# A change to a kernel

A Trainium2 kernel in raw Bass for eight cores. Each change is traced through the code before it is run; then its result is given, and at the end why.

## The inputs

The reference program's inputs, by name, type and shape, before any split over the cores:

~~~text
L0_attn_a_x: float32 [4, 512, 256]
L0_attn_a_qkv_w: float32 [16, 48]
L0_attn_a_conv_w0: float32 [8, 1, 3, 3]
L0_attn_a_conv_b0: float32 [8]
L0_attn_a_conv_w1: float32 [8, 1, 3, 3]
L0_attn_a_conv_b1: float32 [8]
L0_attn_a_proj_w: float32 [16, 16]
L0_attn_a_proj_b: float32 [16]
L0_attn_a_ln_w: float32 [16]
L0_attn_a_ln_b: float32 [16]
L0_attn_b_w_qkv: float32 [768, 256]
L0_attn_b_b_qkv: float32 [768]
L0_ffn_gate_W_packed: int32 [2048, 128]
L0_ffn_gate_scales: float32 [2048, 8]
L0_ffn_up_W_packed: int32 [2048, 128]
L0_ffn_up_scales: float32 [2048, 8]
L0_ffn_down_W_packed: int32 [256, 1024]
L0_ffn_down_scales: float32 [256, 64]
~~~

## The kernel

This version passes the check below. Parts that the changes do not touch are left out, as marked.

~~~python
from collections import namedtuple
from contextlib import ExitStack
import numpy as np
import concourse.bass as bass
from concourse import mybir
P = 128
CORES = 8
PAIR = 2
ROWS, D = 512, 256
RT = ROWS // P
OWN = ROWS // PAIR
QT = OWN // P
GRP = 32
OGRP = GRP // PAIR
KT = D // P
CH = 16
HCH = CH // 2
WIN = 8
HALVES = D // (WIN * CH)
WG = RT * HALVES
BLK = WIN * HCH
F = 2048
NCH = F // P
QB = 32
NH, HD = 16, 16
HG = P // HD
OW = 2 * HD + 1
CHUNK = 6
PR = 3
EPS = 1e-5
ROOT_BITS, ROOT_LINE, ROOT_CUBE, ROOT_LAST = 0x5F202000, 1.6808161, 0.70257502, 0.375
NEG = -1e30
X_EXP = 11
W_EXP = 12
I_EXP = -8
WB_EXP = 6
MAX_EXP = 8
MQK, MKQ = 2 * P, P // PAIR
C_ID = 0
C_MQK = C_ID + P
C_MKQ = C_MQK + MQK
C_COS = C_MKQ + MKQ
C_SIN = C_COS + ROWS
C_ALL = C_SIN + ROWS
QK_STRIP = {1: (0, 512), 0: (512, 256)}
KQ_STRIP = {3: (0, 64), 0: (64, 256), 1: (320, 192), 2: (512, 128)}
STRIPS = 640
PAD = MKQ
SIDE = PAD + STRIPS // 2
KEYS_OF = ({0: (0, P), 1: (1, 0)}, {0: (0, 2 * P), 1: (1, P), 2: (1, 2 * P), 3: (0, 0)})
PICKED = 4
MATRICES = ("gate", "up", "down")
QUARTERS = 4
PIECE = F // QUARTERS
PIECES = ((0, 0), (1, 0), (2, 0), (0, 1), (1, 1), (2, 1), (0, 2), (1, 2), (2, 2), (0, 3), (1, 3), (2, 3))
READY = {piece: n + 1 for n, piece in enumerate(PIECES)}
EARLY = 3
SIGNALS = """
# ... lines 59 to 72 left out
LASTING = """
x_taken x_rows_in attn_b_weights_in a_back0 a_back1 codes_in0 codes_in1 codes_in2 codes_decoded weight_f32_ready weight_hi_ready weight_lo_ready x_out_stored
""".split() + [f"scales_in{n}" for n in range(len(PIECES))]
ROW_SIGNALS = "var_ready rstd_ready xn_ready xt_ready xt_evacuated xt_lo_ready dve_chain".split()
FEED_SIGNALS = ROW_SIGNALS + """
# ... lines 78 to 80 left out
def program(nc, x, x_rows, a_qkv_blocks, a_shifted_blocks, a_proj_blocks, a_taps, a_conv_bias, a_proj_w, a_rows,
# ... lines 82 to 85 left out
    ALU = mybir.AluOpType
    ACT = mybir.ActivationFunctionType
    AX = mybir.AxisListType
    ctx = ExitStack()
    with ctx:
        def sb(name, shape, dt=f32):
            return ctx.enter_context(nc.sbuf_tensor(name, shape, dt))
        s = {}
        for name in SIGNALS + LASTING:
            s[name] = ctx.enter_context(nc.semaphore(name))
        shared = s
        def signals_of(stage, names):
            own = {name: ctx.enter_context(nc.semaphore(f"{name}_{stage}")) for name in names}
            return {**shared, **own}
# ... lines 100 to 104 left out
        cos_t = con[:, C_COS:C_COS + ROWS]
        sin_t = con[:, C_SIN:C_SIN + ROWS]
# ... lines 107 to 121 left out
        wb_hi = sb("wb_hi", [P, KT, 5, NH * HD], f16)
        wb_lo = sb("wb_lo", [P, KT, 5, NH * HD], f16)
# ... lines 124 to 143 left out
        xh, xl = (row_memory[:, (6 + n) * ROWS:(7 + n) * ROWS].bitcast(f16).rearrange("p (k r) -> p k r", k=KT)
                  for n in range(2))
# ... lines 146 to 149 left out
        PRODUCTS = 2 * WG * WIN * WIN * HCH
        CODES_AT = PRODUCTS
        QKV_AT = CODES_AT + 3 * F + 3 * F // 4
        TEMPS_AT = QKV_AT + 2 * F
# ... lines 154 to 169 left out
        banks = ctx.enter_context(nc.psum_tensor("banks", [P, 8, 512], f32))
        def bank(i, n=1):
            return banks[:, i:i + n, :].rearrange("p a b -> p (a b)")
        def chain(eng, sem):
            count = [0]
            def link(ins):
                count[0] += 1
                ins.then_inc(sem, 1)
                eng.wait_ge(sem, count[0])
            return link
        def ln_gather(s, dve, link, tiles):
            for j in tiles:
                ins = nc.vector.bn_aggr(mv[:, j, :], stats[:, j, :])
            link(ins)
            here = slice(tiles[0], tiles[-1] + 1)
            nc.vector.tensor_scalar(veps[:, here], mv[:, here, 1], EPS, 2.0 ** (-2 * X_EXP), ALU.add, ALU.mult
                                    ).then_inc(s["var_ready"], 1)
        def end_stats(dve, link, n):
            for j in range(n * QT, (n + 1) * QT):
                dve.wait_ge(first_feed["f_done"], j + 1)
                ins = nc.vector.bn_stats(stats[:, j, :], X[:, j, :])
            link(ins)
            ln_gather(second_rows, dve, link, range(n * QT, (n + 1) * QT))
        def ln_root(s, pool, tiles, n=0):
            pool.wait_ge(s["var_ready"], n + 1)
            here = slice(tiles[0], tiles[-1] + 1)
            nc.gpsimd.tensor_tensor(rstd[:, here], veps[:, here], half_neg[:, here], ALU.pow).then_inc(s["rstd_ready"], 1)
        def ln_apply(s, dve, src, tiles, n=0):
            dve.wait_ge(s["rstd_ready"], n + 1)
            for j in tiles:
                nc.vector.tensor_scalar(xn[:, j, :], src[:, j, :], mv[:, j, 0:1], rstd[:, j:j + 1],
                                        ALU.subtract, ALU.mult).then_inc(s["xn_ready"], 1)
        def keep_clock(o, count):
            for _ in range(count):
                nc.tensor.matmul(o, w_hi[0][:, F - P:F], w_hi[0][:, F - ROWS:F], start=True, stop=True)
        def turned_bank(n, kt):
            return bank((6, 4)[n] + kt)
        def transpose_rows(s, pe, columns, tiles, n=0):
            for j in tiles:
                pe.wait_ge(s["xn_ready"], j + 1)
                for kt in range(KT):
                    ins = nc.tensor.transpose(turned_bank(n, kt)[:, j * P:(j + 1) * P], columns(xn[:, j, :], kt), ident)
            ins.then_inc(s["xt_ready"], 1)
# ... lines 213 to 228 left out
        R = 3
# ... lines 230 to 233 left out
        LAG = 2
# ... lines 235 to 253 left out
        def wb_piece(w, n):
            return w.rearrange("p k n -> p (k n)")[:, n * D * KT:(n + 1) * D * KT]
        wb_parts = [w[:].rearrange("p k w n -> p k (w n)") for w in (wb_hi, wb_lo)]
        def window_view(t, br, which=None):
            v = t[:, :, which, :] if which is not None else t.rearrange("p a b c -> p a (b c)")
            v = v.rearrange("p a (b c) -> p a b c", c=HCH)
            return v if br == 0 else v.rearrange("p a b c -> p b a c")
        def by_channel(br, g):
            if br:
                return tuple(qk_cols[:, w, g] for w in range(2))
            return tuple(qkv_rows[:, g, w, :].rearrange("p (c t) -> p c t", t=WIN) for w in range(2))
        def by_token(br, which):
            if br:
                return v_cols[:, :, which, :].rearrange("p a (t c) -> p t a c", c=HCH)
            return qkv_rows[:, :, 2 + which, :].rearrange("p g (t c) -> p g t c", c=HCH)
        BYTE_LOW = 0x0F0F0F0F
        FLOAT_BITS = -0x71FF7200
# ... lines 271 to 283 left out
        def decode_values(dve, n):
            m, c2 = PIECES[n]
            dve.wait_ge(s["codes_decoded"], n + 1)
            dve.wait_ge(s[f"scales_in{n}"], 16)
            if n >= 2:
                dve.wait_ge(s["weight_lo_ready"], n - 1)
            g = scale[m][:, c2 * PIECE:(c2 + 1) * PIECE].unsqueeze(1).broadcast_to([P, 2, PIECE])
            nc.vector.scalar_tensor_tensor(wf[n % 2][:].rearrange("p (e n) -> p e n", e=2), mag[n % 2][:],
                                           rpow2[:, m:m + 1], g, ALU.mult, ALU.mult
                                           ).then_inc(s["weight_f32_ready"], 1)
        def piece_of(w, n):
            m, c2 = PIECES[n]
            if m < 2:
                return w[m][:].rearrange("p (k f) -> p k f", k=KT)[:, :, c2 * PIECE:(c2 + 1) * PIECE]
            return w[m][:, 2 * c2 * PIECE:2 * (c2 + 1) * PIECE].rearrange("p (c e h) -> p e c h", e=2, h=D)
        def values_of(n):
            o = wf[n % 2][:].rearrange("p (e n) -> p e n", e=2)
            return o if PIECES[n][0] < 2 else o.rearrange("p e (c h) -> p e c h", h=D)
        def weight_hi(act, n):
            act.wait_ge(s["weight_f32_ready"], n + 1)
            nc.scalar.activation(piece_of(w_hi, n), values_of(n), ACT.Copy).then_inc(s["weight_hi_ready"], 1)
        def weight_lo(dve, n):
            dve.wait_ge(s["weight_hi_ready"], n + 1)
            nc.vector.tensor_tensor(piece_of(w_lo, n), values_of(n), piece_of(w_hi, n), ALU.subtract
                                    ).then_inc(s["weight_lo_ready"], 1)
        LATE_AT = dict(zip((0, 1, 3, 4, 5, 7, 8, 9, 11), range(EARLY, len(PIECES))))
        WB_AT, WB_PIECES = NCH - 6, 5
        HALVED = {0: (0, 1, 2, 3), 3: (1, 2, 3)}
        def halved_by(stage, n):
            return sum(len(HALVED.get(t, ())) for t in range(stage)) + HALVED[stage].index(n) + 1
        def halve(dve, stage):
            for n in HALVED[stage]:
                dve.wait_ge(s["a_product"], WG * stage + 2 * n + 2)
                lower, upper = (prod[stage % 2][:, x * HCH // 2:(x + 1) * HCH // 2, 2 * n:2 * n + 2].rearrange(
                    "p c g b -> p c (g b)") for x in range(2))
                nc.vector.tensor_tensor(lower, lower, upper, ALU.add).then_inc(s["a_halved"], 1)
# ... lines 320 to 339 left out
        def second_half(t, f, m):
            return t[BLK:].rearrange("p f (i a r) -> p f a i r", a=WIN, r=4)[:, f, 4 * m:4 * m + 4]
        def second_turned(f, m):
            return bank(6 + m)[BLK:].rearrange("p (a f i r) -> p f a i r", f=2, i=16, r=4)[:, f]
        def add_attention(dve, n):
            dve.wait_ge(s["x_rows_in"], 16)
            dve.wait_ge(s[f"a_back{n}"], 16 * QT)
            for j in range(n * QT, (n + 1) * QT):
                nc.vector.tensor_tensor(X[:, j], X[:, j], a_back[:, j], ALU.add).then_inc(s["x_taken"], 1)
        def prepare():
            def sync(sp):
                def load_scale(n):
                    m, c2 = PIECES[n]
                    cols = slice(c2 * PIECE, (c2 + 1) * PIECE)
                    sc = (gate_scale_t, up_scale_t, down_scale_t)[m]
                    sp.dma_start(scale[m][:, cols], sc[:, cols].unsqueeze(1).broadcast_to(
                        [D // QB, QB // 2, PIECE])).then_inc(s[f"scales_in{n}"], 16)
                def attn_a(dst, src):
                    sp.dma_start(dst, src).then_inc(s["attn_a_weights_in"], 16)
                for j in range(RT):
                    sp.dma_start(X[:, j], x[0, j * P:(j + 1) * P]).then_inc(s[f"a_x_in{j}"], 16)
# ... lines 361 to 383 left out
                for j in range(RT):
                    dst = scratch[:, j * P * CH:(j + 1) * P * CH].rearrange("c (p w) -> p c w", w=CH)
                    sp.wait_ge(s["a_tok_ready"], j + 1)
                    sp.dma_start(dst, t4[:, j]).then_inc(s[f"a_stored{j // QT}"], 16)
                for o in range(PAIR):
                    sp.wait_ge(s[f"a_stored{o}"], 16 * QT)
                    for t in range(QT):
                        sp.dma_start(a_back[:, QT * o + t],
                                     back[t * CH // QT:(t + 1) * CH // QT, o * OGRP:(o + 1) * OGRP]
                                     ).then_inc(s[f"a_back{o}"], 16)
            def gpsimd(pool):
                nc.gpsimd.memset(half_neg[:], -0.5).then_inc(s["constants_set"], 1)
                nc.gpsimd.memset(zeros[:], 0.0).then_inc(s["constants_set"], 1)
                nc.gpsimd.memset(ones[:], 1.0).then_inc(s["constants_set"], 1)
                nc.gpsimd.memset(two_rows[:], 0.0).then_inc(s["constants_set"], 1)
                pool.wait_ge(s["constants_set"], 4)
                for n in (0, GRP):
                    nc.gpsimd.memset(two_rows[n:n + 1], 1.0).then_inc(s["constants_set"], 1)
                pool.wait_ge(s["constants_set"], 6)
                for n in range(2):
                    pool.wait_ge(s["a_var_ready"], n + 1)
                    here = slice(n * QT, (n + 1) * QT)
                    nc.gpsimd.tensor_tensor(a_rstd[:, here], a_veps[:, here], half_neg[:, here], ALU.pow
                                            ).then_inc(s["a_rstd_ready"], 1)
                pool.wait_ge(s["weight_f32_ready"], 1)
                pool.wait_ge(s["attn_a_weights_in"], 16 * 5)
                xt3 = xna[:].rearrange("p j (t c) -> p (j t) c", c=CH)
                nc.gpsimd.tensor_tensor(xt3, xt3, lb.unsqueeze(1).broadcast_to([P, RT * CH, CH]), ALU.add
                                        ).then_inc(s["a_xn_biased"], 1)
# ... lines 413 to 574 left out
            def vector(dve):
                link = chain(dve, s["dve_chain_a"])
                nc.vector.memset(w_hi[0][:, F - ROWS:F], 0.0).then_inc(s["clock_words_set"], 1)
                def taps_of(br, tap):
                    return conv[:, br, tap, :].unsqueeze(1).broadcast_to([P, WIN, HCH])
# ... lines 580 to 610 left out
                def scale_max_own():
                    dve.wait_ge(s["scale_max_turned"], 1)
                    link(nc.vector.tensor_reduce(smax_own[:], bank(4)[0:3, 0:P], AX.X, ALU.max))
                    nc.vector.tensor_scalar(smax_diag[:], ident[0:3, 0:3], smax_own[:, 0:1], None, ALU.mult
                                            ).then_inc(s["scale_max_spread"], 1)
                def take_projected():
                    dve.wait_ge(s["conv_bias_projected"], 1)
                    nc.vector.tensor_tensor(pb_, pb_, bank(5)[:, 0:CH], ALU.add).then_inc(s["conv_bias_taken"], 1)
                    dve.wait_ge(s["scale_max_all"], 1)
                    nc.vector.tensor_scalar(gmax[:], bank(4)[:, P:P + 3], 1e-30, None, ALU.max
                                            ).then_inc(s["scale_max_taken"], 1)
                def centre_projection():
# ... lines 623 to 631 left out
                    for n, row in enumerate((pb_, pb_w[:])):
                        link(nc.vector.tensor_copy(bias_parts[:, n], row))
                        nc.vector.tensor_tensor(bias_parts[GRP:GRP + 1, n], row[GRP:GRP + 1], bias_parts[GRP:GRP + 1, n],
                                                ALU.subtract).then_inc(s["a_bias_ready"], 1)
                def scale_powers():
                    dve.wait_ge(s["scale_max_taken"], 1)
                    link(nc.vector.tensor_scalar(pow2[:].bitcast(i32), gmax[:].bitcast(i32), 0x7F800000, None,
                                                 ALU.bitwise_and))
                    link(nc.vector.reciprocal(rpow2[:], pow2[:]))
                    link(nc.vector.tensor_scalar(rpow2[:], rpow2[:], 2.0 ** (W_EXP + 14), None, ALU.mult))
                def softmax(br):
                    s64 = score[br][:].rearrange("p g i j -> p (g i) j")
                    S = bank(br).rearrange("p (w j) -> p w j", j=WIN)
                    dve.wait_ge(s["a_summed"], 4 * (br + 1))
                    link(nc.vector.tensor_reduce(smx[br][:], S, AX.X, ALU.max))
                    nc.vector.tensor_tensor(s64, S, smx[br][:].unsqueeze(2).broadcast_to([P, WG * WIN, WIN]),
                                            ALU.subtract).then_inc(s["a_score_shifted"], 1)
                def probabilities(br):
                    s64 = score[br][:].rearrange("p g i j -> p (g i) j")
                    r = rsum[br][:].rearrange("p g i -> p (g i)")
                    dve.wait_ge(s["a_exp_ready"], br + 1)
                    link(nc.vector.tensor_reduce(r, s64, AX.X, ALU.add))
                    link(nc.vector.reciprocal(r, r))
                    nc.vector.tensor_tensor(s64, s64, r.unsqueeze(2).broadcast_to([P, WG * WIN, WIN]), ALU.mult
                                            ).then_inc(s["a_prob_ready"], 1)
                    dve.wait_ge(s["a_prob_ready"], br + 1)
# ... lines 658 to 679 left out
                TH = RT * CH // 2
                full = [P, TH, CH]
                def half_of(t, m):
                    return t[:, m * RT * D // 2:(m + 1) * RT * D // 2].rearrange("p (t c) -> p t c", c=CH)
# ... lines 684 to 726 left out
        def gate_bank(i):
            return bank((0, 1, 6)[i % 3])
        def up_bank(i):
            return bank((2, 3, 7)[i % 3])
        def feed_forward(last):
# ... lines 732 to 735 left out
            G = ROWS // rows
            NST = NCH // G
            per_bank = tiles // 2
            def down_tile(j):
                return bank(4 + j // per_bank)[:, j % per_bank * D:(j % per_bank + 1) * D]
            def sync(sp):
                if not last:
                    sp.wait_ge(s["a_summed"], 16)
                    sp.dma_start(wb32, b_qkv_t.rearrange("(k p) w n -> p k (w n)", p=P)
                                 ).then_inc(s["b_weights_f32_in"], 16)
                if last:
                    sp.wait_ge(s["f_done"], tiles)
                    sp.dma_start(out.rearrange("(j p) w -> p j w", p=P), xn[:, 0:tiles]
                                 ).then_inc(s["x_out_stored"], 16)
                    sp.wait_ge(s["x_out_stored"], 16)
            def gpsimd(pool):
                for n, these in enumerate(parts):
                    ln_root(s, pool, these, n)
            def scalar(act):
# ... lines 755 to 757 left out
                for n, these in enumerate(parts):
                    act.wait_ge(s["xt_ready"], n + 1)
                    cols = slice(these[0] * P, (these[-1] + 1) * P)
                    for kt in range(KT):
                        nc.scalar.copy(xh[:, kt, cols], turned_bank(n, kt)[:, cols]).then_inc(s["xt_evacuated"], 1)
                def gelu(i):
                    act.wait_ge(s["gate_ready"], i + 1)
                    if i >= 2:
                        act.wait_ge(s["inter_ready"], i - 1)
                    nc.scalar.activation(gl[i % 2], gate_bank(i), ACT.Gelu_apprx_tanh, scale=c_ge[:, 0:1]
                                         ).then_inc(s["gelu_ready"], 1)
                def inter_hi(i):
                    act.wait_ge(s["inter_ready"], i + 1)
                    if i >= R:
                        act.wait_ge(s["down_used"], i - R + 1)
                    nc.scalar.copy(ih[i % R], inter[i % R]).then_inc(s["inter_hi_ready"], 1)
# ... lines 774 to 785 left out
            def tensor(pe):
# ... lines 787 to 792 left out
                def even_and_odd(r, kt):
                    return r.rearrange("p (m k) -> p k m", k=KT)[:, kt]
                transpose_rows(s, pe, even_and_odd, parts[0])
                keep_clock(bank(0), 1)
                def hidden(m, i, o, part=None):
                    cols = slice(0, rows) if part is None else slice(part[0] * P, (part[-1] + 1) * P)
                    for g in range(G):
# ... lines 800 to 856 left out
            def vector(dve):
                link = chain(dve, s["dve_chain"])
                def row_stats(these):
                    for j in these:
                        dve.wait_ge(s["x_taken"], j + 1)
                        ins = nc.vector.bn_stats(stats[:, j, :], X[:, j, :])
                    link(ins)
                def low_parts(n):
                    cols = slice(parts[n][0] * P, (parts[n][-1] + 1) * P)
                    for kt in range(KT):
                        dve.wait_ge(s["xt_evacuated"], KT * n + kt + 1)
                        nc.vector.tensor_tensor(xl[:, kt, cols], turned_bank(n, kt)[:, cols], xh[:, kt, cols],
                                                ALU.subtract).then_inc(s["xt_lo_ready"], 1)
                if last:
                    ln_gather(s, dve, link, parts[0])
# ... lines 872 to 888 left out
                def inter_lo(i):
                    dve.wait_ge(s["inter_hi_ready"], i + 1)
                    if i >= R:
                        dve.wait_ge(s["down_used"], i - R + 1)
                    nc.vector.tensor_tensor(il[i % R], inter[i % R], ih[i % R], ALU.subtract
                                            ).then_inc(s["inter_lo_ready"], 1)
# ... lines 895 to 916 left out
                def rows_end(j):
                    dve.wait_ge(s["down_finished"], j // per_bank + 1)
                    nc.vector.scalar_tensor_tensor((xn if last else X)[:, j], down_tile(j), c_dn[:, 0:1], X[:, j],
                                                   ALU.mult, ALU.add).then_inc(s["f_done"], 1)
# ... lines 921 to 929 left out
        va = part([P, RT, NH, OW + 1], f16)
        qf = part([P, 4, ROWS])
        rsin = part([P, 4, ROWS])
        rh = part([P, 4, ROWS], f16)
        rl = part([P, 4, ROWS], f16)
        def turn_bank(t, swap):
            if t == 3:
                return bank(5)[:, swap * OWN:(swap + 1) * OWN]
            return bank((0, 2, 6)[t] + swap)
        def turn_of(t):
            return t // 2, (0, 1, 1, 0)[t]
        def wide(which):
            return ROWS if which else OWN
        def by_core(v):
            return v.rearrange("p (o c k) -> p o c k", o=PAIR, k=OGRP)
        def in_order(v):
            return v.rearrange("p (c o k) -> p o c k", o=PAIR, k=OGRP)
        def own_rows(v):
            return v.rearrange("p (c o k) -> p o c k", o=PAIR, k=OGRP)[:, 0]
        vf = part([P, RT, NH, HD])
        pt = [part([P, 2, STRIPS // 2]) for _ in range(PR)]
        padded = part([P, 2 * PR, 2, SIDE], f16)
        ph_w, pl_w = ([padded[:, x * PR + n] for n in range(PR)] for x in range(2))
        ph, pl = ([w[:, :, PAD:] for w in ws] for ws in (ph_w, pl_w))
        nmax = sb("nmax", [P, NH * QT])
        mxh = sb("mxh", [2 * QT, 2, 2, P], f16)
        rec = sb("rec", [P, QT, CHUNK])
        osc = sb("osc", [P, QT, CHUNK, HD])
        ring = 2
        steps = NH + 2
        AHEAD = 5
        PAIRED = 4
        SHARED = 3
        halves = [range(QT), range(QT, RT)]
        PICK_ORDER = ((0, 0), (1, 0), (1, 1), (1, 2), (1, 3), (0, 2))
        def pick_bank(which, n):
            return bank(n) if which else bank(4 + n // 2)
        def max_bank(q):
            return bank(2) if q else bank(4)
        def score_base(n):
            return ring * (n % 2) if n < PAIRED else 0
        def out_bank(c):
            return bank((6, 7, 3)[c])[:, 0:QT * CHUNK * OW].rearrange("p (j n c) -> p j n c", j=QT, c=OW)
        def column_bank():
            return bank(4, 2)
        def attention_b():
            s = second_rows
            def sync(sp):
                sp.wait_ge(first_feed["down_finished"], 2)
                sp.dma_start(ks[64:67], ring_rows[0:3]).then_inc(s["b_max_row_in"], 16)
                sp.dma_start(qs[64:65], ring_rows[3:4, :, 0:OWN]).then_inc(s["b_max_row_in"], 16)
                def spill_out(t):
                    g, which = turn_of(t)
                    first = (PICKED, HG)[g]
                    rows = slice(HD * first % P, P)
                    for lo, src, ready in ((0, rh, "b_hi_ready"), (1, rl, "b_lo_ready")):
                        sp.wait_ge(s[ready], t + 1)
                        sp.dma_start(spill[which, first:HG * (g + 1), lo, :, 0:wide(which)],
                                     src[rows, t, 0:wide(which)]).then_inc(s[f"b_spilled{t}"], 16)
                def stack(t):
# ... lines 990 to 994 left out
                    dst = (qs, ks)[which]
                    sp.dma_start(dst[0:2 * HD, heads, :], both).then_inc(stacked, 16)
                    if which:
                        sp.dma_start(dst[2 * HD:4 * HD, heads, :], both).then_inc(stacked, 16)
                    else:
                        for c, lo in ((2, 1), (3, 0)):
# ... lines 1001 to 1007 left out
                def max_row(q):
                    max_in = s[f"b_max_in{q % 2}"]
                    if q >= 2:
                        sp.wait_ge(max_in, 32 * (q // 2))
                    for lo in range(2):
                        sp.wait_ge(s["b_max_lo"] if lo else s["b_max_hi"], q + 1)
                        sp.dma_start(qs[65 + lo:66 + lo, 2 * q:2 * q + 2, :].rearrange(
                            "o n (t r) -> o (n t) r", r=P), mxh[:, q % 2, lo, :]).then_inc(max_in, 16)
                spill_out(2)
                max_row(0)
                spill_out(3)
                stack(2)
                max_row(1)
                stack(3)
                for q in range(2, NH // 2):
                    max_row(q)
            def gpsimd(pool):
                for n in range(2):
                    ln_root(s, pool, halves[n], n)
                nc.gpsimd.memset(va[:, :, :, 2 * HD:2 * HD + 1], 1.0).then_inc(s["b_heads_set"], 1)
                nc.gpsimd.memset(padded[:, :, :, 0:PAD].rearrange("p n s c -> p (n s) c"), 0.0
                                 ).then_inc(s["b_pads_set"], 1)
                pool.wait_ge(s["b_heads_set"], 1)
                pool.wait_ge(s["b_pads_set"], 1)
                for t in range(4):
                    w = wide(turn_of(t)[1])
                    pool.wait_ge(s["b_hi_ready"], t + 1)
                    nc.gpsimd.tensor_tensor(rl[:, t, 0:w], qf[:, t, 0:w], rh[:, t, 0:w], ALU.subtract
                                            ).then_inc(s["b_lo_ready"], 1)
                for n in range(NH):
                    if n == 2:
                        pool.wait_ge(s["b_vhi_ready"], 1)
                        nc.gpsimd.tensor_tensor(va[:, :, :, HD:2 * HD], vf, va[:, :, :, 0:HD], ALU.subtract
                                                ).then_inc(s["b_vlo_ready"], 1)
                    pool.wait_ge(s["b_phi_ready"], n + 1)
                    if n >= PR:
                        pool.wait_ge(s["b_av_done"], n - PR + 1)
                    mine = slice(0, 1 if n >= NH - SHARED else 2)
                    nc.gpsimd.tensor_tensor(pl[n % PR][:, mine], pt[n % PR][:, mine], ph[n % PR][:, mine], ALU.subtract
                                            ).then_inc(s["b_plo_ready"], 1)
            def scalar(act):
# ... lines 1049 to 1054 left out
                def parts_hi(t):
                    w = wide(turn_of(t)[1])
                    act.wait_ge(s["b_rope_ready"], t + 1)
                    nc.scalar.copy(rh[:, t, 0:w], qf[:, t, 0:w]).then_inc(s["b_hi_ready"], 1)
                def max_hi(q):
                    act.wait_ge(s["b_max_t_ready"], q + 1)
                    if q >= 2:
                        act.wait_ge(s[f"b_max_in{q % 2}"], 32 * (q // 2))
                    nc.scalar.activation(mxh[:, q % 2, 0, :], max_bank(q)[0:2 * QT, 0:P], ACT.Copy,
                                         scale=2.0 ** -MAX_EXP).then_inc(s["b_max_hi"], 1)
                parts_hi(0)
                parts_hi(1)
                for k, (which, n) in enumerate(PICK_ORDER):
# ... lines 1068 to 1070 left out
                    dst = ks[0:4 * HD, n] if which else qs[0:4 * HD, n:n + 2].rearrange("p n r -> p (n r)")
                    nc.scalar.copy(dst, pick_bank(which, n)[0:4 * HD]).then_inc(s["b_picked_out"], 1)
                max_hi(0)
                parts_hi(3)
                def probabilities(n):
                    act.wait_ge(s["b_kq_ready"], n + 1)
                    if n >= PR:
                        act.wait_ge(s["b_plo_ready"], n - PR + 1)
                    nc.scalar.activation(pt[n % PR].rearrange("p s c -> p (s c)"), column_bank()[:, 0:STRIPS], ACT.Exp,
                                         scale=float(HD) ** -0.5).then_inc(s["b_exp_ready"], 1)
                def probabilities_hi(n):
                    act.wait_ge(s["b_exp_ready"], n + 1)
                    if n >= PR:
                        act.wait_ge(s["b_av_done"], n - PR + 1)
                    nc.scalar.copy(ph[n % PR], pt[n % PR]).then_inc(s["b_phi_ready"], 1)
# ... lines 1086 to 1090 left out
                act.wait_ge(s["b_v_out"], 1)
                act.wait_ge(s["b_heads_set"], 1)
                nc.scalar.copy(va[:, :, :, 0:HD], vf).then_inc(s["b_vhi_ready"], 1)
                for n in range(2, NH):
                    if n % 2 == 0 and n // 2 + 1 < NH // 2:
# ... lines 1096 to 1098 left out
            def tensor(pe):
                def by_half(r, kt):
                    return r[:, kt * P:(kt + 1) * P]
                keep_clock(bank(0), 4)
                transpose_rows(s, pe, by_half, halves[0])
                keep_clock(bank(0), 1)
                def three(o, left, right, half=None):
                    n = 0
                    for a, b_, ready in ((0, 0, "xt_evacuated"), (1, 0, None), (0, 1, "xt_lo_ready")):
                        for kt in range(KT):
                            if half is not None and ready:
                                pe.wait_ge(s[ready], KT * half + kt + 1)
                            ins = nc.tensor.matmul(o, left(a, kt), right(b_, kt),
                                                   start=n == 0, stop=n == 3 * KT - 1)
                            n += 1
                    return ins
                def project(t, swaps=(0, 1)):
                    g, which = turn_of(t)
                    for swap in swaps:
                        three(turn_bank(t, swap)[:, 0:wide(which)],
                              lambda a, kt: (wb_hi, wb_lo)[a][:, kt, 2 * which + swap, g * P:(g + 1) * P],
                              lambda a, kt: (xh, xl)[a][:, kt, :] if which else own_rows((xh, xl)[a][:, kt, :]),
                              half=t if t < 2 and swap == 0 else None).then_inc(s["b_qk_projected"], 1)
                project(0)
                transpose_rows(s, pe, by_half, halves[1], 1)
                project(1)
                project(2)
                def project_values(j):
                    three(bank(6 + j // 2)[:, (j % 2) * D:(j % 2 + 1) * D],
                          lambda a, kt: (xh, xl)[a][:, kt, j * P:(j + 1) * P],
                          lambda a, kt: (wb_hi, wb_lo)[a][:, kt, 4, :]).then_inc(s["b_v_ready"], 1)
                for k, (which, n) in enumerate(PICK_ORDER):
                    pe.wait_ge(s["b_rope_sum"], 4 if which and n >= 2 else 2)
                    w = wide(which)
                    for m in range(1 if which else 2):
                        for lo, (src, ready) in enumerate(((rh, "b_hi_ready"), (rl, "b_lo_ready"))):
                            pe.wait_ge(s[ready], 1 + which)
                            ins = nc.tensor.matmul(pick_bank(which, n)[0:4 * HD, m * w:(m + 1) * w],
                                                   picks[:, n + m, which, lo, :], src[:, which, 0:w],
                                                   start=lo == 0, stop=lo == 1)
                    ins.then_inc(s["b_picked"], 1)
                def row_scores(n):
                    if n < PICKED:
                        pe.wait_ge(s["b_picked_out"], (3, 5, 6, 6)[n])
                    if n == PICKED:
                        pe.wait_ge(s["b_stacked0"], 16 * 5)
                    if n == HG:
                        pe.wait_ge(s["b_stacked1"], 16 * 5)
                    S = bank(score_base(n), ring)
                    for k, (t, (o, w)) in enumerate(QK_STRIP.items()):
                        if n >= 2:
                            pe.wait_ge(s["b_max_taken"], QT * (n - 1 if n > PAIRED else n - 2) + k + 1)
                        nc.tensor.matmul(S[:, o:o + w], qs[0:65, n, t * P:(t + 1) * P], ks[0:65, n, 0:w],
                                         start=True, stop=False, skip_group_check=True)
                        nc.tensor.matmul(S[:, o + w - MQK:o + w], eye_bf, mask_qk,
                                         start=False, stop=True, skip_group_check=True
                                         ).then_inc(s["b_qk_ready"], 1)
                def max_turn(q):
                    pe.wait_ge(s["b_max_taken"], 2 * QT * (q + 1))
                    if q >= 2:
                        pe.wait_ge(s["b_max_lo"], q)
                    nc.tensor.transpose(max_bank(q)[0:2 * QT, 0:P],
                                        nmax[:, 2 * QT * q:2 * QT * (q + 1)], ident
                                        ).then_inc(s["b_max_t_ready"], 1)
                def column_scores(n):
                    if n:
                        pe.wait_ge(s["b_exp_ready"], n)
                    S = column_bank()
# ... lines 1167 to 1175 left out
                def values(n):
                    if n == 0:
                        pe.wait_ge(s["b_v_out"], 1)
                        pe.wait_ge(s["b_vlo_ready"], 1)
                        pe.wait_ge(s["b_pads_set"], 1)
                    pe.wait_ge(s["b_plo_ready"], n + 1)
                    if n >= NH - SHARED:
                        pe.wait_ge(s["b_plo_shared"], n - (NH - SHARED) + 1)
                    for j in range(QT):
                        o = out_bank(n // CHUNK)[:, j, n % CHUNK]
                        for t, (side, at) in KEYS_OF[j].items():
                            for x, part_ in enumerate((ph_w, pl_w)):
                                ins = nc.tensor.matmul(o, part_[n % PR][:, side, at:at + P], va[:, t, n, 0:OW],
                                                       start=t == 0 and x == 0,
                                                       stop=t == len(KEYS_OF[j]) - 1 and x == 1)
                    ins.then_inc(s["b_av_done"], 1)
                pe.wait_ge(s["b_max_row_in"], 32)
                row_scores(0)
                row_scores(1)
                pe.wait_ge(s["b_picked_out"], len(PICK_ORDER))
                project(3)
                max_turn(0)
                row_scores(2)
                row_scores(3)
                pe.wait_ge(s["b_rope_sum"], 6)
                project_values(0)
                project_values(1)
                row_scores(4)
                pe.wait_ge(s["b_rope_sum"], 8)
                column_scores(0)
                project_values(2)
                max_turn(1)
                column_scores(1)
                row_scores(5)
                project_values(3)
                row_scores(6)
                keep_clock(bank(3), 3)
                max_turn(2)
                keep_clock(bank(3), 4)
                column_scores(2)
# ... lines 1216 to 1220 left out
                for n in range(4, steps):
                    if n % 2 == 0 and n < NH - 2:
                        keep_clock(bank(3), 1)
                    if n % 2 == 0 and n // 2 + 1 < NH // 2:
                        max_turn(n // 2 + 1)
                    if n < NH:
                        column_scores(n)
# ... lines 1228 to 1231 left out
            def vector(dve):
                link = chain(dve, s["dve_chain"])
                def low_parts(n):
                    for kt in range(KT):
                        dve.wait_ge(s["xt_evacuated"], KT * n + kt + 1)
                        nc.vector.tensor_tensor(in_order(xl[:, kt, :])[:, n], by_core(turned_bank(n, kt))[:, n],
                                                in_order(xh[:, kt, :])[:, n], ALU.subtract
                                                ).then_inc(s["xt_lo_ready"], 1)
                ln_apply(s, dve, X, halves[0], 0)
                end_stats(dve, link, 1)
                low_parts(0)
                ln_apply(s, dve, X, halves[1], 1)
                low_parts(1)
                dve.wait_ge(s["tables_in"], 16)
                def rope_sums(t):
                    g, which = turn_of(t)
                    w = wide(which)
                    for swap, (dst, table) in enumerate(((qf, cos_t), (rsin, sin_t))):
                        dve.wait_ge(s["b_qk_projected"], 2 * t + swap + 1)
                        o, src, tab = dst[:, t, 0:w], turn_bank(t, swap)[:, 0:w], table
                        if not which:
                            tab = own_rows(table)
                            o, src = (v.rearrange("p (c k) -> p c k", k=OGRP) for v in (o, src))
                        nc.vector.scalar_tensor_tensor(o, src, bqk[:, which, swap, g:g + 1], tab,
                                                       ALU.add, ALU.mult).then_inc(s["b_rope_sum"], 1)
                def rope_add(t):
                    w = wide(turn_of(t)[1])
                    dve.wait_ge(s["b_rope_sum"], 2 * t + 2)
                    nc.vector.tensor_tensor(qf[:, t, 0:w], qf[:, t, 0:w], rsin[:, t, 0:w], ALU.add
                                            ).then_inc(s["b_rope_ready"], 1)
                def values_out(tiles):
                    for j in tiles:
                        dve.wait_ge(s["b_v_ready"], 2 * (j // 2) + 2)
                        ins = nc.vector.scalar_tensor_tensor(
                            vf[:, j],
                            bank(6 + j // 2)[:, (j % 2) * D:(j % 2 + 1) * D].rearrange(
                                "p (n c) -> p n c", c=HD), 2.0 ** -(X_EXP + WB_EXP), bv[:], ALU.mult, ALU.add)
                    if tiles[-1] == RT - 1:
                        ins.then_inc(s["b_v_out"], 1)
                for t in range(3):
                    rope_sums(t)
                    rope_add(t)
                def maxima(n):
                    for k, (t, (o, w)) in enumerate(QK_STRIP.items()):
                        dve.wait_ge(s["b_qk_ready"], QT * n + k + 1)
                        nc.vector.tensor_reduce(nmax[:, QT * n + t:QT * n + t + 1],
                                                bank(score_base(n), ring)[:, o:o + w], AX.X, ALU.max,
                                                negate=True).then_inc(s["b_max_taken"], 1)
                def max_lo(q):
                    dve.wait_ge(s["b_max_hi"], q + 1)
                    if q >= 2:
                        dve.wait_ge(s[f"b_max_in{q % 2}"], 32 * (q // 2))
                    nc.vector.scalar_tensor_tensor(mxh[:, q % 2, 1, :], max_bank(q)[0:2 * QT, 0:P], 2.0 ** -MAX_EXP,
                                                   mxh[:, q % 2, 0, :], ALU.mult, ALU.subtract
                                                   ).then_inc(s["b_max_lo"], 1)
                def rows_out(c):
                    size = min(CHUNK, NH - c * CHUNK)
                    dve.wait_ge(s["b_av_done"], c * CHUNK + size)
                    T = out_bank(c)[:, :, 0:size]
                    r, o = rec[:, :, 0:size], osc[:, :, 0:size]
                    link(nc.vector.reciprocal(r, T[:, :, :, 2 * HD]))
                    for j in range(QT):
                        ins = nc.vector.tensor_reduce(o[:, j], T[:, j, :, 0:2 * HD].rearrange(
                            "p n (x c) -> p n c x", x=2), AX.X, ALU.add)
                    link(ins)
                    link(nc.vector.tensor_tensor(o, o, r.unsqueeze(3).broadcast_to([P, QT, size, HD]), ALU.mult))
                    xo = X[:, 0:QT, c * CHUNK * HD:(c * CHUNK + size) * HD].rearrange("p j (n c) -> p j n c", c=HD)
                    link(nc.vector.tensor_tensor(xo, xo, o, ALU.add))
                maxima(0)
                maxima(1)
                dve.wait_ge(s["b_qk_projected"], 8)
                rope_sums(3)
                max_lo(0)
                rope_add(3)
                maxima(2)
                maxima(3)
                maxima(4)
                values_out(range(2))
                max_lo(1)
                maxima(5)
                values_out(range(2, RT))
                maxima(6)
                for n in range(2, NH - 2):
                    if n % 2 == 0:
                        max_lo(n // 2 + 1)
                    if n + AHEAD < NH:
                        maxima(n + AHEAD)
                rows_out(0)
                rows_out(1)
                for n in range(NH - SHARED, NH):
# ... lines 1322 to 1324 left out
                    nc.vector.tensor_tensor(pl[n % PR][:, mine], pt[n % PR][:, mine], ph[n % PR][:, mine],
                                            ALU.subtract).then_inc(s["b_plo_shared"], 1)
                rows_out(2)
                for j in range(QT):
# ... lines 1329 to 1333 left out
        with nc.Block() as block:
            @block.sync
            def _(sp):
                attention_1.sync(sp)
                feed_1.sync(sp)
                attention_2.sync(sp)
                feed_2.sync(sp)
            @block.gpsimd
            def _(pool):
                attention_1.gpsimd(pool)
                feed_1.gpsimd(pool)
                attention_2.gpsimd(pool)
                feed_2.gpsimd(pool)
            @block.scalar
            def _(act):
                attention_1.scalar(act)
                feed_1.scalar(act)
                attention_2.scalar(act)
                feed_2.scalar(act)
            @block.tensor
            def _(pe):
                attention_1.tensor(pe)
                feed_1.tensor(pe)
                attention_2.tensor(pe)
                feed_2.tensor(pe)
            @block.vector
            def _(dve):
                attention_1.vector(dve)
                feed_1.vector(dve)
                attention_2.vector(dve)
                feed_2.vector(dve)
def shape_constants(half):
    c = np.zeros((P, C_ALL), np.float32)
    i = np.arange(P)
# ... lines 1368 to 1382 left out
def head_picks():
    picks = np.zeros((P, PICKED, 2, 2, 4, HD), np.float16)
    d = np.arange(HD)
    for n in range(PICKED):
        for which, order in enumerate(((0, 1, 1, 0), (0, 1, 0, 1))):
            for c, lo in enumerate(order):
                picks[HD * n + d, n, which, lo, c, d] = 1
    return picks.reshape(P, -1)
def kernel(**inputs):
# ... lines 1392 to 1420 left out
    both = np.stack([bias[:, :, 0:2], np.roll(bias[:, :, 0:2], HD // 2, -1)])
# ... lines 1422 to 1426 left out
    def by_chunk(t):
        return t.T.reshape(-1, NCH // 2, P, 2).swapaxes(2, 3).reshape(-1, F)
    def by_pair(t, rows):
        return t.T.reshape(NCH // 2, rows, D).swapaxes(0, 1).reshape(rows, F)
    def low_bytes(t):
        t = np.ascontiguousarray(t.reshape(P, QUARTERS, 2, PIECE // 2).swapaxes(2, 3)).reshape(P, F)
        return np.ascontiguousarray(t.view(np.uint8).reshape(P, F, t.dtype.itemsize)[:, :, 0])
# ... lines 1434 to 1439 left out
    for core in range(CORES):
        b, half = divmod(core, PAIR)
# ... lines 1442 to 1449 left out
    aps = [nc.dram_tensor(f"in_{n}", v.shape, mybir.dt.from_np(v.dtype), kind="ExternalInput").ap()
           for n, v in per_core[0].items()]
    scratch = nc.dram_tensor("scratch", (CH, ROWS * CH), mybir.dt.float32, kind="Internal").ap()
    spill = nc.dram_tensor("spill", (2, NH, 2, HD, ROWS), mybir.dt.float16, kind="Internal").ap()
    out = nc.dram_tensor("out_dram", (OWN, D), mybir.dt.float32, kind="ExternalOutput").ap()
# ... lines 1455 to 1461 left out
~~~

## The check

Each version is built for the chip and then run in the instruction-level simulator with its race detector on. The run must end, and the outputs must be finite and agree with the reference within bounds. A version can fail by a data race, a semaphore race, a deadlock, NaN or inf, wrong values, a read of memory that it has not written, or a refusal by the build. The simulator fills memory that was never written with NaN and refuses most reads of bytes that still belong to an earlier tile.

## Change 1, to the kernel above

~~~diff
--- before.py
+++ after.py
@@ -967,7 +967,7 @@
         def max_bank(q):
             return bank(2) if q else bank(4)
         def score_base(n):
-            return ring * (n % 2) if n < PAIRED else 0
+            return (6, 0, 2)[n] if n < 3 else 0
         def out_bank(c):
             return bank((6, 7, 3)[c])[:, 0:QT * CHUNK * OW].rearrange("p (j n c) -> p j n c", j=QT, c=OW)
         def column_bank():
@@ -1024,12 +1024,13 @@
             def gpsimd(pool):
                 for n in range(2):
                     ln_root(s, pool, halves[n], n)
-                nc.gpsimd.memset(va[:, :, :, 2 * HD:2 * HD + 1], 1.0).then_inc(s["b_heads_set"], 1)
-                nc.gpsimd.memset(padded[:, :, :, 0:PAD].rearrange("p n s c -> p (n s) c"), 0.0
-                                 ).then_inc(s["b_pads_set"], 1)
-                pool.wait_ge(s["b_heads_set"], 1)
-                pool.wait_ge(s["b_pads_set"], 1)
-                for t in range(4):
+                for t in (0, 2, 3):
+                    if t == 2:
+                        nc.gpsimd.memset(va[:, :, :, 2 * HD:2 * HD + 1], 1.0).then_inc(s["b_heads_set"], 1)
+                        nc.gpsimd.memset(padded[:, :, :, 0:PAD].rearrange("p n s c -> p (n s) c"), 0.0
+                                         ).then_inc(s["b_pads_set"], 1)
+                        pool.wait_ge(s["b_heads_set"], 1)
+                        pool.wait_ge(s["b_pads_set"], 1)
                     w = wide(turn_of(t)[1])
                     pool.wait_ge(s["b_hi_ready"], t + 1)
                     nc.gpsimd.tensor_tensor(rl[:, t, 0:w], qf[:, t, 0:w], rh[:, t, 0:w], ALU.subtract
@@ -1118,16 +1119,25 @@
                         three(turn_bank(t, swap)[:, 0:wide(which)],
                               lambda a, kt: (wb_hi, wb_lo)[a][:, kt, 2 * which + swap, g * P:(g + 1) * P],
                               lambda a, kt: (xh, xl)[a][:, kt, :] if which else own_rows((xh, xl)[a][:, kt, :]),
-                              half=t if t < 2 and swap == 0 else None).then_inc(s["b_qk_projected"], 1)
+                              half=0 if t == swap == 0 else None).then_inc(s["b_qk_projected"], 1)
+                def project_keys(half):
+                    for swap in range(2):
+                        ins = three(in_order(turn_bank(1, swap))[:, half],
+                                    lambda a, kt: (wb_hi, wb_lo)[a][:, kt, 2 + swap, 0:P],
+                                    lambda a, kt: in_order((xh, xl)[a][:, kt, :])[:, half],
+                                    half=half if swap == 0 else None)
+                        if half:
+                            ins.then_inc(s["b_qk_projected"], 1)
                 project(0)
+                project_keys(0)
                 transpose_rows(s, pe, by_half, halves[1], 1)
-                project(1)
+                project_keys(1)
                 project(2)
                 def project_values(j):
                     three(bank(6 + j // 2)[:, (j % 2) * D:(j % 2 + 1) * D],
                           lambda a, kt: (xh, xl)[a][:, kt, j * P:(j + 1) * P],
                           lambda a, kt: (wb_hi, wb_lo)[a][:, kt, 4, :]).then_inc(s["b_v_ready"], 1)
-                for k, (which, n) in enumerate(PICK_ORDER):
+                def pick(which, n):
                     pe.wait_ge(s["b_rope_sum"], 4 if which and n >= 2 else 2)
                     w = wide(which)
                     for m in range(1 if which else 2):
@@ -1139,7 +1149,9 @@
                     ins.then_inc(s["b_picked"], 1)
                 def row_scores(n):
                     if n < PICKED:
-                        pe.wait_ge(s["b_picked_out"], (3, 5, 6, 6)[n])
+                        pe.wait_ge(s["b_picked_out"], (2, 3, 6, 6)[n])
+                    if n == 0:
+                        pe.wait_ge(s["b_rope_sum"], 6)
                     if n == PICKED:
                         pe.wait_ge(s["b_stacked0"], 16 * 5)
                     if n == HG:
@@ -1147,7 +1159,7 @@
                     S = bank(score_base(n), ring)
                     for k, (t, (o, w)) in enumerate(QK_STRIP.items()):
                         if n >= 2:
-                            pe.wait_ge(s["b_max_taken"], QT * (n - 1 if n > PAIRED else n - 2) + k + 1)
+                            pe.wait_ge(s["b_max_taken"], QT * (n - 1 if n >= PAIRED else n - 2) + k + 1)
                         nc.tensor.matmul(S[:, o:o + w], qs[0:65, n, t * P:(t + 1) * P], ks[0:65, n, 0:w],
                                          start=True, stop=False, skip_group_check=True)
                         nc.tensor.matmul(S[:, o + w - MQK:o + w], eye_bf, mask_qk,
@@ -1189,12 +1201,16 @@
                                                        start=t == 0 and x == 0,
                                                        stop=t == len(KEYS_OF[j]) - 1 and x == 1)
                     ins.then_inc(s["b_av_done"], 1)
+                for which, n in PICK_ORDER[0:4]:
+                    pick(which, n)
                 pe.wait_ge(s["b_max_row_in"], 32)
                 row_scores(0)
+                for which, n in PICK_ORDER[4:]:
+                    pick(which, n)
                 row_scores(1)
+                max_turn(0)
                 pe.wait_ge(s["b_picked_out"], len(PICK_ORDER))
                 project(3)
-                max_turn(0)
                 row_scores(2)
                 row_scores(3)
                 pe.wait_ge(s["b_rope_sum"], 6)
@@ -1241,12 +1257,12 @@
                 end_stats(dve, link, 1)
                 low_parts(0)
                 ln_apply(s, dve, X, halves[1], 1)
-                low_parts(1)
                 dve.wait_ge(s["tables_in"], 16)
-                def rope_sums(t):
+                def rope_sums(t, swaps=(0, 1)):
                     g, which = turn_of(t)
                     w = wide(which)
-                    for swap, (dst, table) in enumerate(((qf, cos_t), (rsin, sin_t))):
+                    for swap in swaps:
+                        dst, table = ((qf, cos_t), (rsin, sin_t))[swap]
                         dve.wait_ge(s["b_qk_projected"], 2 * t + swap + 1)
                         o, src, tab = dst[:, t, 0:w], turn_bank(t, swap)[:, 0:w], table
                         if not which:
@@ -1268,9 +1284,17 @@
                                 "p (n c) -> p n c", c=HD), 2.0 ** -(X_EXP + WB_EXP), bv[:], ALU.mult, ALU.add)
                     if tiles[-1] == RT - 1:
                         ins.then_inc(s["b_v_out"], 1)
-                for t in range(3):
-                    rope_sums(t)
-                    rope_add(t)
+                rope_sums(0)
+                rope_add(0)
+                low_parts(1)
+                rope_sums(1)
+                rope_add(1)
+                rope_sums(2, (0,))
+                dve.wait_ge(s["b_hi_ready"], 2)
+                dve.wait_ge(s["b_lo_ready"], 1)
+                nc.vector.tensor_tensor(rl[:, 1], qf[:, 1], rh[:, 1], ALU.subtract).then_inc(s["b_lo_ready"], 1)
+                rope_sums(2, (1,))
+                rope_add(2)
                 def maxima(n):
                     for k, (t, (o, w)) in enumerate(QK_STRIP.items()):
                         dve.wait_ge(s["b_qk_ready"], QT * n + k + 1)
@@ -1299,9 +1323,8 @@
                     link(nc.vector.tensor_tensor(xo, xo, o, ALU.add))
                 maxima(0)
                 maxima(1)
-                dve.wait_ge(s["b_qk_projected"], 8)
+                max_lo(0)
                 rope_sums(3)
-                max_lo(0)
                 rope_add(3)
                 maxima(2)
                 maxima(3)
~~~

### Trace

1. The diff, in order.
- `score_base`: head 0 uses banks 6,7; head 1 uses 0,1; head 2 uses 2,3; heads 3 and up use 0,1.
- Pool: the loop becomes `(0, 2, 3)`, and the `va` and `padded` memsets move after t=0.
- `project`: half argument only for t=0, swap 0. New `project_keys(half)` writes half columns of banks 2,3.
- PICK loop becomes `pick`; four picks run before `row_scores(0)` and two after.
- `row_scores`: picked counts (2,3,6,6), a new `b_rope_sum` wait of 6, and `n >= PAIRED` in the max wait.
- PE: `max_turn(0)` moves before `project(3)`.
- DVE: `rope_sums` gains `swaps`; `low_parts(1)` moves after `rope_add(0)`; DVE forms `rl[:, 1]`.
- DVE: `max_lo(0)` moves before `rope_sums(3)`, and `dve.wait_ge(s["b_qk_projected"], 8)` goes.

2. Score banks. Can head 0 in 6,7 overwrite the projection of t=2, which also lies in 6,7?
- `rope_sums(2)` raises `b_rope_sum` to 5 and 6, and `row_scores(0)` waits for 6. Closed.
- Head 1 overwrites picks in banks 0 and 1; copies 2 and 3 of PICK_ORDER are (1,0) and (1,1), so `b_picked_out` 3 covers both.
- Head 2 in 2,3 waits for 6 copies.
- Head 3 in 0,1 waits for `b_max_taken` 2*(3-2)+k+1 = 3, 4, which are `maxima(1)`.
- Head 4 waits for 7, 8 (`maxima(3)`); head 5 for 9, 10; head 15 for 29, 30. Each is the previous tenant of banks 0,1.
- `project_values(0)` and `(2)` reuse 6 and 7 after `max_turn(0)` waited for `b_max_taken` 4, past `maxima(0)`.
- `max_turn(1)` in bank 2 waits for 8, past `maxima(2)`.

3. Pool and `b_lo_ready`. Order wanted: Pool t=0 makes 1, DVE t=1 makes 2, Pool t=2 makes 3, Pool t=3 makes 4. Can Pool's t=2 increment stand in for DVE's?
- Pool t=2 waits for `b_hi_ready` 3, which needs `b_rope_ready` 3, from `rope_add(2)`. That add stands after the DVE subtract in the DVE queue, which the Trainium skill's TensorE page gives as strict FIFO.
- DVE itself waits for `b_lo_ready` 1 before its increment. PE's waits of 1 and 2 and SP's of 3 and 4 keep their meaning.
- Operands: `qf[:, 1]` comes from `rope_add(1)` and is covered by `b_hi_ready` 2, since ACT waited for `b_rope_ready` 2. `rl[:, 1]` is all 512 columns, equal to `wide(1)`. All operands are SBUF, partition 0, legal for DVE.
- The later memsets still precede their users: ACT waits for `b_heads_set`, `values(0)` for `b_pads_set`.

4. `project_keys`. Half 0 writes the o=0 columns of banks 2 and 3, 256 columns each; half 1 writes the o=1 columns. Does the second group's start destroy the first half?
- The skill's PSUM page says that `first_mm` clears bits over the bank, not data. Group 0 has ended with its last matmul before group 1 opens, so nothing of group 0 accumulates afterwards. Its data stay.
- Input: `low_parts(n)` writes `in_order(xl)[:, n]`, the same columns that `half` reads; waits are `xt_evacuated` and `xt_lo_ready` up to 2 for half 0 and up to 4 for half 1. The ACT writes of `xh` in this stage are in left-out lines.
- Counts: project(0) gives 1, 2; only half 1 gives 3, 4; project(2) gives 5, 6; project(3) gives 7, 8. `rope_sums(1)` waits for 3 and 4, by which time both swaps' halves are done where read.

5. Moved `low_parts(1)`. It reads banks 4,5, and `pick(0,0)` writes bank 4 behind `b_rope_sum` 2, which now comes earlier than `low_parts(1)`. Is the bank still free? PE passed `project_keys(1)`, which waited for `xt_lo_ready` 4, the last of `low_parts(1)`. Closed. `pick(0,2)` in bank 5 follows the same wait.

6. Cycles. DVE `rope_sums(2,(0,))` needs 5 projections, all issued by PE with no wait on picks. DVE then needs `parts_hi(1)` and Pool t=0, both fed by earlier adds. `pick(1,0)` needs `b_lo_ready` 2, given by DVE. `row_scores(0)` needs two copies. ACT's `max_hi(0)` follows six copies, and PE issues all six picks before `max_turn(0)`. ACT's three left-out lines in the pick loop are not guessed at. No printed cycle.

7. `max_turn(0)` earlier. It writes bank 4 after the copy of pick (0,0), counted by `b_picked_out` 2. `column_scores(0)` takes banks 4,5 after `b_rope_sum` 8; DVE issues `max_lo(0)` before those sums, so bank 4 has been read. Closed.

8. The removed wait of 8. Where does t=3 project? `return bank(5)[:, swap * OWN:(swap + 1) * OWN]`: swap 0 takes columns 0 to 255, swap 1 takes 256 to 511 of the same bank 5, all four quadrants.
- PE in `project(3)`: six matmuls for swap 0, increment to 7, then at once six for swap 1, increment to 8.
- DVE in `rope_sums(3)`: swap 0 waits for 2*3+0+1 = 7, then reads bank 5 columns 0 to 255.
- So between 7 and 8, DVE reads bank 5 while PE writes bank 5. Before the change the wait of 8 stood ahead of both sums.

9. Does the new position of `max_lo(0)` supply the missing order? It waits for `b_max_hi` 1, which needs `max_turn(0)`. That transpose is issued before `project(3)`, so `b_max_hi` says nothing about the second group.
- No wait on PE holds swap 1 until the sum has read: `project(3)` has `half=None`, hence no waits inside, and `b_rope_sum` 8 is awaited only later.
- Timing does not separate them either. After `max_turn(0)` the path of one ACT instruction on 128 columns and one small DVE instruction is short beside twelve 256-column matmuls, so DVE likely sits waiting for 7 and starts just as swap 1 starts.

10. Is disjoint column use enough? The skill's PSUM page says no: a TensorE write and a VectorE access to one bank and quadrant collide even at disjoint columns, raise an error and return wrong read data. The other t values put the swaps in separate banks, so their waits of 2t+1 stay sound; only t=3 shares a bank.

11. Weighing. The counts, bank turnover, mixed increments and half-key groups all close on printed lines. What remains is the unordered pair of step 8: the DVE sum of swap 0 reads bank 5 while PE writes swap 1 there. The bytes differ, so it is a bank conflict rather than a byte overlap; a detector that judged bytes alone would let it through, which leaves some room for a pass. The forecast is a data race by PSUM bank conflict.

Verdict before the run: it fails with a data race (chance of passing: 22 in 100).

### Result

The version failed with a data race.

~~~text
PsumBankConflict: PSUM bank conflict (core 0): DVE READ(banks) and the earlier PE WRITE(banks) both use PSUM bank 5, partitions 0-31, and nothing orders them: the earlier instruction is PE instruction #750 and engine DVE is only synchronized with PE instructions through #744.
Prior Instruction I-1541 :  PE Matmult out=[dt.float32@banks_set+2816:[[4096, 128], [1, 256]]] in=[dt.float16@row_memory_set+7680:[[8192, 128], [32, 16], [1, 16]], dt.float16@wb_hi_set+1664:[[2560, 128], [1, 128]]] start_tensor_calc=False stop_tensor_calc=True tile_size=(128, 128) tile_position=(0, 0)  update:S[b_qk_projected]++1
Current Instruction I-3040 : DVE TensorScalarPtr wait:S[b_qk_projected]>=7 out=[dt.float32@arena_set+8768:[[23040, 128], [1, 256]]] in=[dt.float32@banks_set+2560:[[4096, 128], [1, 256]], dt.float32@bqk_set+1:[[8, 128], [1, 1]], dt.float32@con_set+448:[[1472, 128], [32, 16], [1, 16]]] op0=AluOpType.add reverse0=False op1=AluOpType.mult reverse1=False apply_transpose=False is_tensor_scalar_addr=False is_scalar_tensor_tensor=True is_tensor_tensor_scan=False negate_second_output=False  update:S[b_rope_sum]++1
~~~

## Trying a fix

Step 8 found it. `I-1541` is the last swap 1 matmul (`banks_set+2816`, bank 5 column 256); `I-3040` reads swap 0 at `+2560`, holding only `b_qk_projected` 7. PE #744 to #750 spans that six-matmul group. The repair restores the deleted wait of 8, keeping `max_lo(0)` first.

~~~diff
--- before.py
+++ after.py
@@ -1325,4 +1325,5 @@
                 maxima(1)
                 max_lo(0)
+                dve.wait_ge(s["b_qk_projected"], 8)
                 rope_sums(3)
                 rope_add(3)
~~~

Count 8 comes from the last matmul of `project(3)`, so both sums read bank 5 after PE has finished there, and `column_scores(0)` waits for `b_rope_sum` 8 before reusing it. No cycle appears: `max_turn(0)` precedes `project(3)`, which needs nothing DVE issues after `max_lo(0)`. The remaining risk is a later conflict in the new head-to-bank rotation that the first failure hid; the printed waits cover it, so a pass is likely. Chance of passing: 88 in 100.

The patched version passed the check.

The run confirms that with the restored wait of 8 the version passes, its score banks, split counts and half-key groups kept; the patched version was not run on a chip. The patch cures the fault. It gives up only the overlap of DVE's swap 0 sum with PE's swap 1 matmuls in bank 5, the overlap that was the fault. A PE wait for `b_rope_sum` 7 between the two groups of `project(3)` would be another place, which was not run. In the message's numbers, the swap 1 group is PE #745 to #750; #744 is the last matmul of swap 0, the one that the wait of 7 covers.

## Why change 1 failed

The deciding rule is that of step 10, from the Trainium skill's page on PSUM: two engines in one bank and quadrant at once collide even on disjoint columns, raising `PSUM_COLLISION` and mostly returning wrong read data. A chip would be harmed when the accesses overlap, which nothing prevents.

Before the change `dve.wait_ge(s["b_qk_projected"], 8)` stood ahead of `rope_sums(3)` and made its own wait for 7 harmless.

The trace in hindsight. The forecast was right. Steps 8 to 10 decided it and hold: the shared bank 5, the wait of 7 against the second group, `max_lo(0)` giving no order, and columns being no defence.

Step 9's timing estimate, "starts just as swap 1 starts", is a guess that no run shows; the race does not need it. Step 4 rested partly on the left-out ACT lines that write `xh`, and step 6 on the three left-out lines of ACT's pick loop.

The patched version differs from the failing one by the one wait. Step 11's doubt about a detector judging bytes alone is settled by the message, and the new score banks, split `b_lo_ready` counts and half-key groups pass the simulator.

To carry over. When a wait before a PSUM read is removed, compare banks and quadrants rather than columns: if two matmul groups share a bank and a quadrant, the reader needs the count of the last group that PE may issue there without waiting for the read, not only of the group it reads.
